# A change to a kernel

A Trainium2 kernel in raw Bass. Each change is traced through the code before it is run; then its result is given, and at the end why.

## The inputs

From the reference program:

~~~python
kernel_name = 'mk_decoder_preln_d1_seqx_r4_4657a9'
~~~

The reference program's inputs, by name, type and shape:

~~~text
x: float32 [8, 256, 512]
ctx_2048: float32 [8, 256, 512]
L0_attn_in_proj_w: float32 [10272, 512]
L0_attn_conv_w: float32 [6144, 1, 4]
L0_attn_conv_b: float32 [6144]
L0_attn_dt_bias: float32 [32]
L0_attn_A_log: float32 [32]
L0_attn_D: float32 [32]
L0_attn_norm_w: float32 [4096]
L0_attn_out_proj_w: float32 [512, 4096]
L0_ffn_gate_up_proj: float32 [4, 512, 1024]
L0_ffn_down_proj: float32 [4, 512, 512]
~~~

## The kernel

This version passes the check below. Parts that the changes do not touch are left out, as marked.

~~~python
from contextlib import ExitStack
import concourse.bass as bass
from concourse import mybir
F32 = mybir.dt.float32
F32R = mybir.dt.float32r
BF16 = mybir.dt.bfloat16
ALU = mybir.AluOpType
ACT = mybir.ActivationFunctionType
AX_X = mybir.AxisListType.X
P = 128
E = 512
KT = E // P
NB, S = 8, 256
TOK = NB * S
# ... lines 15 to 20 left out
HPG = H // G
# ... lines 22 to 25 left out
CTAPS = 4
CP = CTAPS + 1
XH = 8
XD = S // XH
# ... lines 30 to 34 left out
def after(eng, sem, value):
    if isinstance(value, int) and value <= 0:
        return
    eng.wait_ge(sem, value)
def placed(eng, value):
    return value if isinstance(value, int) else eng.snap(value)
def back(g, s, d, n):
    return g + (s - d) // n, (s - d) % n
# ... lines 43 to 76 left out
def prepare(nc, sh, half):
    n = f"p{half}_"
    with ExitStack() as ctx:
        def sb(name, shape, dt):
            return ctx.enter_context(nc.sbuf_tensor(n + name, shape, dt))
        def ps(name):
            return ctx.enter_context(nc.psum_tensor(n + name, [P, 512], F32))
# ... lines 84 to 114 left out
        hi_ok = sh.sem(n + "hi_ready")
# ... lines 116 to 129 left out
        with nc.Block() as block:
# ... lines 131 to 172 left out
            def _(dve):
# ... lines 174 to 206 left out
                dve.tensor_scalar(sh.dt_half[:, :, :].rearrange("p h t -> p t h"), dt[:, :, :], 0.5, None,
                                  ALU.mult).then_inc(dt_ok, 1)
                dve.scalar_tensor_tensor(out=dta[:, :, :], in0=dt[:, :, :], scalar=-1.0,
                                         in1=apos[:, :].unsqueeze(1).broadcast_to([P, HT, H]),
                                         op0=ALU.mult, op1=ALU.mult).then_inc(dta_ok, 1)
# ... lines 212 to 218 left out
                for r in range(3):
# ... lines 220 to 225 left out
                    dve.tensor_scalar(rows[:, 3 + r, SEG_L:SEG_L + HALF], rows[:, r, SEG_R:SEG_R + HALF],
                                      -1.0, None, ALU.mult).then_inc(chain, 1)
# ... lines 228 to 279 left out
def state_inputs(nc, sh, half):
    n = f"b{half}_"
    NC = 2 * NQ
    with ExitStack() as ctx:
        def sb(name, shape, dt):
            return ctx.enter_context(nc.sbuf_tensor(n + name, shape, dt))
        def ps(name):
            return ctx.enter_context(nc.psum_tensor(n + name, [P, 512], F32))
        raw = sb("raw", [P, 2, KT, P], F32)
# ... lines 289 to 312 left out
        with nc.Block() as block:
            @block.sync
            def _(sp):
                def body(g):
                    for i in range(2):
                        at = placed(sp, col(g, i))
                        after(sp, w_lo_ok, 2 * g + i - 1)
                        sp.dma_start(raw[:, i, :, :], winv[:, :, bass.ds(at, P)]).then_inc(w_ld[i], 16)
# ... lines 321 to 367 left out
            def _(act):
                def split(g, i, first):
# ... lines 370 to 373 left out
                    act.activation(w_hi[:, i, :, :], raw[:, i, :, :], ACT.Copy).then_inc(w_hi_ok, 1)
# ... lines 375 to 380 left out
                def copy(g, b, first):
# ... lines 382 to 384 left out
                    act.activation(cbt[:, b, :], prod[b][:, 0:TRI], ACT.Copy).then_inc(out_ok, 1)
                def body(g, first, second=False):
                    for c in range(NC):
# ... lines 388 to 395 left out
                        act.activation(cb[:, c, :], pin[c][:, :], ACT.Identity,
                                       bias=sh.convp[:, bass.ds(j, 1), CTAPS],
                                       scale=sh.convp[:, bass.ds(j, 1), CTAPS - 1]).then_inc(tap_ok, 1)
# ... lines 399 to 413 left out
            def _(dve):
                def gated(g, c):
# ... lines 416 to 418 left out
                    dve.scalar_tensor_tensor(out=o, in0=o, scalar=1.0, in1=cb[:, c, :],
                                             op0=ALU.add, op1=ALU.mult).then_inc(bc_ok, 1)
                def body(g, first):
                    for c in range(NC):
                        j = cpar(g, c // NQ)
                        dve.wait_ge(tap_ok, NC * g + c + 1)
                        for d in range(1, CTAPS):
# ... lines 426 to 428 left out
                            dve.scalar_tensor_tensor(out=o, in0=two(pin[c][:, :])[:, :, 0:S - d],
                                                     scalar=sh.convp[:, bass.ds(j, 1), CTAPS - 1 - d], in1=o,
                                                     op0=ALU.mult, op1=ALU.add).then_inc(conv_ok, 1)
# ... lines 432 to 439 left out
def state_space(nc, sh, half):
    n = f"s{half}_"
    NS = NQ * HPG
    NT = CHUNK // P
    NSTR = 3 * HPG
    RING = 4
# ... lines 446 to 453 left out
    with ExitStack() as ctx:
        def sb(name, shape, dt):
            return ctx.enter_context(nc.sbuf_tensor(n + name, shape, dt))
        def ps(name):
            return ctx.enter_context(nc.psum_tensor(n + name, [P, 512], F32))
        raw = sb("raw", [P, RING, 512], F32)
# ... lines 460 to 481 left out
        sem = lambda name: sh.sem(n + name)
# ... lines 483 to 485 left out
        scaled, hi_ok, lo_ok = sem("o_scaled"), sem("whi_ready"), sem("wlo_ready")
# ... lines 487 to 508 left out
        def known(first, s, d):
            return not first or s >= d
# ... lines 511 to 516 left out
        with nc.Block() as block:
            @block.sync
            def _(sp):
                def load(kind, t, g):
# ... lines 521 to 526 left out
                    if kind == "w":
                        sp.dma_start(raw[:, slot, :].rearrange("p (k c) -> p k c", k=KT),
                                     winv[:, :, bass.ds(at, P)]).then_inc(raw_ld[slot], 16)
                    else:
                        sp.dma_start(raw[:, slot, :], woutv[bass.ds(at, P * E)].rearrange("(p e) -> p e", e=E)).then_inc(
                            raw_ld[slot], 16)
                def load_seg(g, j, first):
# ... lines 534 to 536 left out
                    sp.dma_start(seg[32 * j:32 * j + 6, :],
                                 sh.d_seg[bass.ds(at, 1), :, :].rearrange("h r c -> (h r) c")).then_inc(
# ... lines 539 to 543 left out
                def step(g, s, first=False, last=False, tail=False, swap=False):
# ... lines 545 to 564 left out
            def _(pe):
# ... lines 566 to 604 left out
                def step(g, s, first=False, last=False, tail=False):
# ... lines 606 to 638 left out
                    if known(first, s, 2) and not (tail and s >= 2):
                        g2, s2 = back(g, s, 2, NS)
# ... lines 641 to 654 left out
            def _(act):
                def split(kind, t, g, first):
# ... lines 657 to 659 left out
                    if kind == "w":
# ... lines 661 to 663 left out
                        act.activation(w_hi[:, t, :, :], raw[:, slot, :].rearrange("p (k c) -> p k c", k=KT),
                                       ACT.Copy).then_inc(hi_ok, 1)
                    else:
                        if not first:
                            act.wait_ge(out_ok, NT * NQ * g)
                        act.activation(raw[:, slot, :], raw[:, slot, :], ACT.Copy,
                                       scale=sh.normw[:, bass.ds(HPG * g + t, 1)]).then_inc(scaled, 1)
                        act.wait_ge(scaled, HPG * g + t + 1)
                        act.activation(o_hi[:, t, :], raw[:, slot, :], ACT.Copy).then_inc(hi_ok, 1)
                def step(g, s, first=False, last=False, tail=False):
                    k = NS * g + s
                    if not tail:
# ... lines 676 to 680 left out
                        act.activation(cb[:, :], b_hs[s % 2][:, :], ACT.Identity,
                                       bias=sh.convp[:, bass.ds(j, 1), CTAPS],
                                       scale=sh.convp[:, bass.ds(j, 1), CTAPS - 1]).then_inc(tap_ok, 1)
# ... lines 684 to 687 left out
                    if known(first, s, 1) and not (tail and s >= 1):
# ... lines 689 to 692 left out
                        act.activation(sg[:, s1 % 2, :], b_gate[:, :], ACT.Tanh, scale=0.5).then_inc(gtanh_ok, 1)
# ... lines 694 to 701 left out
                    if known(first, s, 2) and not (tail and s >= 2):
                        g2, s2 = back(g, s, 2, NS)
                        act.wait_ge(h_ok, k - 1)
                        if s2 % HPG == 0 and not first:
                            act.wait_ge(out_ok, NT * (NQ * g2 + s2 // HPG - 1))
                        act.activation(h_hi[:, s2 // HPG, s2 % HPG, :], hf[:, s2 % 2, :], ACT.Copy).then_inc(hhi_ok, 1)
                        if s2 % HPG:
                            if known(first, s, 3):
                                act.wait_ge(sum_ok, k - 2)
                            act.activation(sq[:, :], hf[:, s2 % 2, :], ACT.Square).then_inc(sq_ok, 1)
# ... lines 712 to 715 left out
            def _(pool):
                def split(kind, t, g):
                    i = nth(kind, t, g)
                    pool.wait_ge(hi_ok, i + 1)
# ... lines 720 to 724 left out
                def step(g, s, first=False, last=False, tail=False):
# ... lines 726 to 734 left out
                    if known(first, s, 2) and not (tail and s >= 2):
                        g2, s2 = back(g, s, 2, NS)
                        pool.wait_ge(hhi_ok, k - 1)
                        pool.tensor_tensor(h_lo[:, s2 // HPG, s2 % HPG, :], hf[:, s2 % 2, :],
                                           h_hi[:, s2 // HPG, s2 % HPG, :].bitcast(F32), ALU.subtract).then_inc(
                            hlo_ok, 1)
                        u2, j2 = NQ * g2 + s2 // HPG, s2 % HPG
                        if j2 == 0:
                            if known(first, s, 2 + HPG):
                                pool.wait_ge(var_ok, u2)
                            pool.tensor_tensor(sqsum[:, :], hf[:, s2 % 2, :], hf[:, s2 % 2, :], ALU.mult).then_inc(
                                sum_ok, 1)
                        else:
                            pool.wait_ge(sq_ok, (HPG - 1) * u2 + j2)
                            if known(first, s, 3):
                                pool.wait_ge(sum_ok, k - 2)
                            pool.tensor_tensor(sqsum[:, :], sqsum[:, :], sq[:, :], ALU.add).then_inc(sum_ok, 1)
                for t in range(PRE):
                    split("w", t, 0)
                walk(pool, step, NS, G, 3)
            @block.vector
            def _(dve):
                def add(s, u, i):
# ... lines 758 to 762 left out
                    dve.scalar_tensor_tensor(out=a, in0=b_out[:, :], scalar=rstd[:, i:i + 1], in1=a,
                                             op0=ALU.mult, op1=ALU.add).then_inc(acc_ok, 1)
                def step(g, s, first=False, last=False, tail=False, swap=False):
                    k = NS * g + s
                    if not tail:
                        j = head(g, s)
                        dve.wait_ge(tap_ok, k + 1)
                        for d in range(1, CTAPS):
# ... lines 771 to 773 left out
                            dve.scalar_tensor_tensor(out=o, in0=two(b_hs[s % 2][:, :])[:, :, 0:S - d],
                                                     scalar=sh.convp[:, bass.ds(j, 1), CTAPS - 1 - d], in1=o,
                                                     op0=ALU.mult, op1=ALU.add).then_inc(conv_ok, 1)
                    prev1 = known(first, s, 1) and not (tail and s >= 1)
                    if prev1:
                        g1, s1 = back(g, s, 1, NS)
                        j1, q1 = head(g1, s1), s1 // HPG
                        dve.wait_ge(turn_ok, k)
                        if known(first, s, 3):
                            dve.wait_ge(y_ok, k - 2)
                        dve.tensor_tensor(xt[:, s1 % 2, :, :], b_turn[:, :].rearrange("p (t c) -> p t c", c=P),
                                          sh.dt_half[:, bass.ds(j1, 1), q1 * NT:(q1 + 1) * NT].rearrange(
                                              "p a t -> p (a t)").unsqueeze(2).broadcast_to([P, NT, P]),
                                          ALU.mult).then_inc(xt_ok, 1)
                    if not tail:
                        dve.wait_ge(tanh_ok, k + 1)
                        dve.scalar_tensor_tensor(out=xs[:, s % 4, :], in0=xs[:, s % 4, :], scalar=1.0,
                                                 in1=cb[:, :], op0=ALU.add, op1=ALU.mult).then_inc(xs_ok, 1)
                    for u, i in tiles(EARLY, g, s, first):
                        add(s, u, i)
                    if prev1:
                        dve.wait_ge(gtanh_ok, k)
                        dve.scalar_tensor_tensor(out=sg[:, s1 % 2, :], in0=sg[:, s1 % 2, :], scalar=1.0,
                                                 in1=b_gate[:, :], op0=ALU.add, op1=ALU.mult).then_inc(sg_ok, 1)
                        dve.wait_ge(exp_ok, 2 * k)
                        m = lm[:, s1 % 2, :, :].rearrange("p b c -> p (b c)")
                        dve.tensor_tensor(m, m, cbt[:, s1, :], ALU.mult).then_inc(m_ok, 1)
                    u = stats(g, s, first)
                    if u is not None:
# ... lines 803 to 805 left out
                        dve.tensor_scalar(vare[:, :], b_var, 1.0 / (HPG * P), NORM_EPS, ALU.mult,
                                          ALU.add).then_inc(vare_ok, 1)
                    if known(first, s, 2) and not (tail and s >= 2):
                        g2, s2 = back(g, s, 2, NS)
                        j2 = head(g2, s2)
                        dve.wait_ge(y_ok, k - 1)
                        if known(first, s, 4):
                            dve.wait_ge(hlo_ok, k - 3)
                            dve.wait_ge(sum_ok, k - 3)
                        dve.scalar_tensor_tensor(out=hf[:, s2 % 2, :], in0=xs[:, s2 % 4, :],
                                                 scalar=sh.dskip[:, bass.ds(j2, 1)], in1=b_y[:, :],
                                                 op0=ALU.mult, op1=ALU.add).then_inc(skip_ok, 1)
                        dve.wait_ge(skip_ok, k - 1)
                        dve.wait_ge(sg_ok, k - 1)
                        dve.tensor_tensor(hf[:, s2 % 2, :], hf[:, s2 % 2, :], sg[:, s2 % 2, :],
                                          ALU.mult).then_inc(h_ok, 1)
                    for u, i in tiles(TILES, g, s, first):
                        add(s, u, i)
                    if first or swap:
                        dve.wait_ge(cbt_ld[s], 32 if swap else 16)
                walk(dve, step, NS, G, HPG + 2, swap=SWAP)
def finish(nc, sh, half):
    n = f"f{half}_"
    with ExitStack() as ctx:
        def sb(name, shape, dt):
            return ctx.enter_context(nc.sbuf_tensor(n + name, shape, dt))
# ... lines 832 to 835 left out
        xn = sb("xn", [P, HT, E], F32)
# ... lines 837 to 842 left out
        rows = slice(half * HALF, (half + 1) * HALF)
        with nc.Block() as block:
            @block.sync
            def _(sp):
                sp.dma_start(sh.d_x1[rows, :].rearrange("(t p) e -> p t e", p=P), sh.acc[:, :, :]).then_inc(x1_st, 16)
                for i in range(2):
                    sp.wait_ge(xn_ok, HT // 2 * (i + 1))
                    t = slice(HT // 2 * i, HT // 2 * (i + 1))
# ... lines 851 to 857 left out
                pool.tensor_tensor(rstd[:, :], vare[:, :], sh.neghalf[:, 0:HT], ALU.pow).then_inc(rstd_ok, 1)
            @block.vector
            def _(dve):
                for t in range(HT):
                    dve.bn_stats(stats[:, t, :], sh.acc[:, t, :]).then_inc(stat_ok, 1)
                for t in range(HT):
                    dve.wait_ge(stat_ok, t + 1)
                    dve.bn_aggr(mv[:, t, :], stats[:, t, :]).then_inc(stat_ok, 1)
                dve.wait_ge(stat_ok, 2 * HT)
                dve.tensor_scalar(vare[:, :], mv[:, :, 1], LN_EPS, None, ALU.add).then_inc(vare_ok, 1)
                dve.wait_ge(rstd_ok, 1)
                for t in range(HT):
                    dve.tensor_scalar(xn[:, t, :], sh.acc[:, t, :], mv[:, t, 0:1], rstd[:, t:t + 1],
                                      ALU.subtract, ALU.mult).then_inc(xn_ok, 1)
def walk(eng, step, steps, rounds, tail, swap=None):
    for s in range(steps):
        step(0, s, first=True)
    start = 1
    if swap:
        with eng.Fori(1, swap) as g:
            for s in range(steps):
                step(g, s)
        for s in range(steps):
            step(swap, s, swap=True)
        start = swap + 1
    with eng.Fori(start, rounds - 1) as g:
        for s in range(steps):
            step(g, s)
    for s in range(steps):
        step(rounds - 1, s, last=True)
    for s in range(tail):
        step(rounds, s, tail=True)
def cross_attention(nc, sh):
    n = "x_"
    NS = 4
    ROUNDS = TOK // P // NS
    HH = P // XD
    NM = KT * HH
    PARTS = 3
    PK = PARTS * XD
    LOW = (2, 1)
    SCALE = float(XD) ** -0.5
    with ExitStack() as ctx:
        def sb(name, shape, dt):
# ... lines 902 to 923 stand in the diff
        hi_ok = [sem("q_hi_ready"), sem("k_hi_ready")]
        stack_ok = [sem("q_stack_ready"), sem("k_stack_ready")]
# ... lines 926 to 933 stand in the diff
            return not first or s >= d
        def landed(g, s):
            return 16 * (NS // 2 * g + s // 2 + 1)
        with nc.Block() as block:
            @block.sync
            def _(sp):
                def step(g, s, first=False, last=False, tail=False):
                    k = NS * g + s
                    if not tail:
                        at = placed(sp, k * P)
                        for w in range(2):
                            if known(first, s, 1):
                                sp.wait_ge(stack_ok[w], k)
                            rows = src[w][bass.ds(at, P), :].rearrange("(h p) e -> p h e", p=XD)
                            for c in range(PARTS):
                                sp.dma_start(raw[w][XD * c:XD * (c + 1), :, :], rows).then_inc(raw_ld[w], 16)
                    if known(first, s, 3):
# ... lines 951 to 957 stand in the diff
                        sp.dma_start(vt[:, s1 % 2, :, :], sh.d_ctxT.rearrange("(i p) t -> p i t", p=P)[
# ... lines 959 to 972 stand in the diff
                        elif known(first, s, 1):
                            pool.wait_ge(stack_ok[1], k)
                        else:
                            pool.wait_ge(mrow_set, 1)
                        low = slice(XD * LOW[w], XD * (LOW[w] + 1))
# ... lines 978 to 984 stand in the diff
                    i, j = m // KT, m % KT
                    if m >= 3:
# ... lines 987 to 1009 stand in the diff
                                  stop=(i == KT - 1), tile_position=(0, XD * h))
                def sums(i):
                    for h in range(HH):
                        c = slice(XD * h, XD * (h + 1))
                        mm = pe.matmul(b_sum[c, :], sh.onesf[:, :], pt[:, i, h, :], start=(i == 0),
                                       stop=(i == KT - 1), tile_position=(0, XD * h))
                    mm.then_inc(pv_ok, 1)
                def step(g, s, first=False, last=False, tail=False):
                    k = NS * g + s
                    old = known(first, s, 1)
                    ps = (s - 1) % NS
# ... lines 1021 to 1032 stand in the diff
                            if m % HH == 1 and m > 2 * HH:
                                sums(m // HH - 2)
                    if old:
                        sums(KT - 2)
# ... lines 1037 to 1043 stand in the diff
                    if old:
                        values(k, g, s, first, ps, KT - 1)
                        sums(KT - 1)
                walk(pe, step, NS, ROUNDS, 1)
            @block.scalar
            def _(act):
                def high(w, h, k, s, first):
                    if h == 0:
# ... lines 1052 to 1060 stand in the diff
                            if known(first, s, 2) and h == 0:
                                act.wait_ge(pv_ok, KT * (k - 2) + i + 1)
# ... lines 1063 to 1099 stand in the diff
                        if not tail:
                            i, j = m // KT, m % KT
# ... lines 1102 to 1109 stand in the diff
                            dve.wait_ge(m_ok, k)
                        part = [mrow[:, :, :].rearrange("p j (h c) -> p j h c", c=XD)[:, :, :, r] for r in range(3)]
                        c = NPART * k
                        dve.tensor_scalar(part[0], mx[:, :, :], -1.0, None, ALU.mult).then_inc(part_ok, 1)
                        dve.wait_ge(part_ok, c + 1)
                        dve.scalar_tensor_tensor(out=mrest[:, 0, :, :], in0=mx[:, :, :], scalar=-1.0, in1=part[0],
                                                 op0=ALU.mult, op1=ALU.subtract).then_inc(part_ok, 1)
                        dve.wait_ge(part_ok, c + 2)
                        dve.tensor_copy(part[1], mrest[:, 0, :, :]).then_inc(part_ok, 1)
                        dve.wait_ge(part_ok, c + 3)
                        dve.tensor_tensor(mrest[:, 1, :, :], mrest[:, 0, :, :], part[1], ALU.subtract).then_inc(
# ... lines 1121 to 1126 stand in the diff
    n = "e_"
    NT = TOK // P
    with ExitStack() as ctx:
        def sb(name, shape, dt):
            return ctx.enter_context(nc.sbuf_tensor(n + name, shape, dt))
        stats = sb("stats", [P, NT, 6], F32)
        mv = sb("mv", [P, NT, 2], F32)
        vare = sb("vare", [P, NT], F32)
        rstd = sb("rstd", [P, NT], F32)
        xn = sb("xn", [P, 2, E], F32)
        turned = [ctx.enter_context(nc.psum_tensor(f"{n}turned{i}", [P, 512], F32)) for i in range(2)]
        x_ld = [sh.sem(f"{n}x_loaded{e}") for e in range(NE)]
        stat_ok, vare_ok, rstd_ok = sh.sem(n + "stats_done"), sh.sem(n + "variance_ready"), sh.sem(n + "rstd_ready")
        xn_ok, turn_ok = sh.sem(n + "xn_ready"), sh.sem(n + "turned_ready")
        hi_ok, lo_ok = sh.sem(n + "hi_ready"), sh.sem(n + "lo_ready")
        with nc.Block() as block:
            @block.sync
            def _(sp):
                xv = sh.d_x2.rearrange("(t p e) c -> e p t c", e=NE, p=P)
                for e in range(NE):
                    sp.dma_start(sh.x2[:, e * KT:(e + 1) * KT, :], xv[e]).then_inc(x_ld[e], 16)
            @block.gpsimd
            def _(pool):
                for e in range(NE):
                    pool.wait_ge(vare_ok, e + 1)
                    t = slice(e * KT, (e + 1) * KT)
                    pool.tensor_tensor(rstd[:, t], vare[:, t], sh.neghalf[:, 0:KT], ALU.pow).then_inc(rstd_ok, 1)
            @block.tensor
            def _(pe):
                for t in range(NT):
                    pe.wait_ge(xn_ok, t + 1)
                    after(pe, lo_ok, t - 1)
                    for k in range(KT):
                        mm = pe.transpose(turned[t % 2][:, k * P:(k + 1) * P], xn[:, t % 2, k * P:(k + 1) * P],
                                          sh.ident[:, :])
                    mm.then_inc(turn_ok, 1)
            @block.scalar
            def _(act):
                for t in range(NT):
                    act.wait_ge(turn_ok, t + 1)
                    act.activation(sh.e_hi[:, :, t * P:(t + 1) * P],
                                   turned[t % 2][:, :].rearrange("p (k c) -> p k c", k=KT), ACT.Copy).then_inc(
                        hi_ok, 1)
            @block.vector
            def _(dve):
                def lo(t):
                    dve.wait_ge(hi_ok, t + 1)
# ... lines 1174 to 1176 left out
                for t in range(NT):
                    if t % KT == 0:
# ... lines 1179 to 1186 left out
                        dve.tensor_scalar(vare[:, t:t + KT], mv[:, t:t + KT, 1], LN_EPS, None, ALU.add).then_inc(
                            vare_ok, 1)
                        dve.wait_ge(rstd_ok, e + 1)
                    after(dve, turn_ok, t - 1)
                    dve.tensor_scalar(xn[:, t % 2, :], sh.x2[:, t, :], mv[:, t, 0:1], rstd[:, t:t + 1],
                                      ALU.subtract, ALU.mult).then_inc(xn_ok, 1)
# ... lines 1193 to 1195 left out
def experts(nc, sh):
    n = "m_"
    NS = FI // P
    NSTR = 3 * NS
    with ExitStack() as ctx:
        def sb(name, shape, dt):
            return ctx.enter_context(nc.sbuf_tensor(n + name, shape, dt))
        def ps(name):
            return ctx.enter_context(nc.psum_tensor(n + name, [P, 512], F32))
        sem = lambda name: sh.sem(n + name)
        RING = 4
        raw = sb("raw", [P, RING, 512], F32)
        w_hi = sb("w_hi", [P, 2 * NS, KT, P], F32R)
        w_lo = sb("w_lo", [P, 2 * NS, KT, P], F32R)
        d_hi = sb("d_hi", [P, NS, E], F32R)
        d_lo = sb("d_lo", [P, NS, E], F32R)
# ... lines 1212 to 1216 left out
        b_g = [ps("b_g0"), ps("b_g1")]
        b_u = [ps("b_u0"), ps("b_u1")]
        b_o = [ps("b_o0"), ps("b_o1")]
        raw_ld = [sem(f"raw_loaded{i}") for i in range(RING)]
        hi_ok, lo_ok = sem("whi_ready"), sem("wlo_ready")
# ... lines 1222 to 1224 left out
        o_ok, add_ok, st_ok = sem("out_ready"), sem("added"), sem("stored")
        winv = sh.d_gu.rearrange("e (k p) c -> e p k c", p=P)
        def known(first, s, d):
            return not first or s >= d
        with nc.Block() as block:
            @block.sync
            def _(sp):
                def tile(g, t):
                    i = NSTR * g + t
                    if not isinstance(g, int) or i >= RING:
                        sp.wait_ge(lo_ok, i - RING + 1)
                    if t < 2 * NS:
                        c = (t // 2) * P + (t % 2) * FI
                        sp.dma_start(raw[:, t % RING, :].rearrange("p (k c) -> p k c", k=KT),
                                     winv[bass.ds(g, 1), :, :, c:c + P].rearrange("e p k c -> (e p) k c")).then_inc(
                            raw_ld[t % RING], 16)
                    else:
                        r = (t - 2 * NS) * P
                        sp.dma_start(raw[:, t % RING, :], sh.d_down[bass.ds(g, 1), r:r + P, :].rearrange(
# ... lines 1244 to 1260 left out
            def _(pe):
                def down(g, s):
# ... lines 1263 to 1265 left out
                    for i in range(NS):
                        after(pe, add_ok, NS * g + i - 1)
                        t = slice(i * P, (i + 1) * P)
# ... lines 1269 to 1272 left out
                        mm.then_inc(o_ok, 1)
                def expert(g):
                    for s in range(NS):
                        k = NS * g + s
                        for half, (bank, ok) in enumerate(((b_g, g_ok), (b_u, u_ok))):
                            pe.wait_ge(lo_ok, NSTR * g + 2 * s + half + 1)
                            after(pe, mid_ok, k - 1)
                            w = 2 * s + half
                            for m, (a, b) in enumerate(((w_hi, sh.e_hi), (w_hi, sh.e_lo), (w_lo, sh.e_hi))):
                                for j in range(KT):
                                    mm = pe.matmul(bank[s % 2][:, :], a[:, w, j, :],
                                                   b[:, j, bass.ds(g * CHUNK, CHUNK)],
# ... lines 1285 to 1292 left out
            def _(act):
                def split(g, t):
                    i = NSTR * g + t
                    act.wait_ge(raw_ld[t % RING], 16 * (NSTR // RING * g + t // RING + 1))
                    if t < 2 * NS:
                        if g:
                            act.wait_ge(u_ok if t % 2 else g_ok, NS * (g - 1) + t // 2 + 1)
                        act.activation(w_hi[:, t, :, :], raw[:, t % RING, :].rearrange("p (k c) -> p k c", k=KT),
                                       ACT.Copy).then_inc(hi_ok, 1)
                    else:
                        if g:
                            act.wait_ge(o_ok, NS * g)
                        act.activation(d_hi[:, t - 2 * NS, :], raw[:, t % RING, :], ACT.Copy).then_inc(hi_ok, 1)
                for t in range(2 * NS):
                    split(0, t)
                for g in range(NE):
                    for s in range(NS):
# ... lines 1310 to 1312 left out
                        act.activation(tg[:, :], b_g[s % 2][:, :], ACT.Tanh, scale=0.5).then_inc(tanh_ok, 1)
                        act.wait_ge(mid_ok, k + 1)
                        if g >= 2:
                            act.wait_ge(o_ok, NS * (g - 1))
                        act.activation(i_hi[:, g % 2, s, :], mid[:, s % 2, :], ACT.Copy, scale=0.5).then_inc(
# ... lines 1318 to 1328 left out
            def _(pool):
                for g in range(NE):
                    for t in range(NSTR):
                        pool.wait_ge(hi_ok, NSTR * g + t + 1)
# ... lines 1333 to 1340 left out
            def _(dve):
                def add(g):
                    for i in range(NS):
                        dve.wait_ge(o_ok, NS * g + i + 1)
                        a = sh.x2[:, g * KT + i, :]
                        dve.tensor_tensor(a, b_o[i % 2][:, :], a, ALU.add).then_inc(add_ok, 1)
                for g in range(NE):
                    for s in range(NS):
# ... lines 1349 to 1351 left out
                        dve.scalar_tensor_tensor(out=act_g[:, :], in0=tg[:, :], scalar=1.0, in1=b_g[s % 2][:, :],
                                                 op0=ALU.add, op1=ALU.mult).then_inc(silu_ok, 1)
# ... lines 1354 to 1356 left out
                        dve.tensor_tensor(mid[:, s % 2, :], act_g[:, :], b_u[s % 2][:, :], ALU.mult).then_inc(
# ... lines 1358 to 1365 left out
def program(nc, x, ctx, ctxT, winT, conv, dtb, alog, D, normw, woutT, gu, down, out):
    with ExitStack() as ec:
        sh = Shared()
        taken = []
        def sem(name):
            taken.append(nc.alloc_semaphore(name=name))
            return taken[-1]
# ... lines 1373 to 1377 left out
        sh.sem = sem
        def keep(stack, name, shape, dt):
            return stack.enter_context(nc.sbuf_tensor(name, shape, dt))
        sh.d_x, sh.d_ctx, sh.d_ctxT, sh.d_winT, sh.d_conv = x, ctx, ctxT, winT, conv
        sh.d_dtb, sh.d_alog, sh.d_D, sh.d_normw, sh.d_woutT = dtb, alog, D, normw, woutT
        sh.d_gu, sh.d_down, sh.d_out = gu, down, out
        sh.d_seg = nc.dram_tensor("seg_rows", (H, 6, SEG_W), BF16, kind="Internal").ap()
        sh.d_cbt = nc.dram_tensor("cbt_rows", (G, P, 4 * TRI), F32, kind="Internal").ap()
        sh.d_x1 = nc.dram_tensor("x1_rows", (TOK, E), F32, kind="Internal").ap()
        sh.d_qn = nc.dram_tensor("query_rows", (TOK, E), F32, kind="Internal").ap()
        sh.d_x2 = nc.dram_tensor("x2_rows", (TOK, E), F32, kind="Internal").ap()
        sh.ident = keep(ec, "ident", [P, P], F32)
        sh.ident_b = keep(ec, "ident_b", [P, P], BF16)
        sh.mask = keep(ec, "mask", [P, P], BF16)
        sh.onesf = keep(ec, "onesf", [P, XD], F32)
        sh.ones_b = keep(ec, "ones_b", [P, P], BF16)
        sh.neghalf = keep(ec, "neghalf", [P, HT], F32)
        sh.convp = keep(ec, "convp", [P, (INNER + 2 * G * P) // P, CP], F32)
        sh.normw = keep(ec, "normw", [P, H], F32)
        sh.dskip = keep(ec, "dskip", [P, H], F32)
# ... lines 1398 to 1452 left out
~~~

## The check

Each version is built for the chip and then run in the instruction-level simulator with its race detector on. The run must end, and the outputs must be finite and agree with the reference within bounds. A version can fail by a data race, a semaphore race, a deadlock, NaN or inf, wrong values, a read of memory that it has not written, or a refusal by the build. The simulator fills memory that was never written with NaN and refuses most reads of bytes that still belong to an earlier tile. The race detector takes semaphore waits and drains, with what follows from them, as order. Queue order serves between TensorE's matmuls and transposes, except in the row-tile case below; on another engine it does not order a compute instruction's write after an earlier compute instruction's read, whatever the distance. It also counts as data races, when nothing orders them, two engines on one PSUM bank and 32-partition quadrant, reads included; two matmuls from different row tiles of one tiling mode into one bank and quadrant; and two Pool instructions in which different Q7 cores both read or both write the same 16 partitions, the cores being counted from each operand's start partition. A wait on an engine's compute instruction covers its earlier compute instructions. Most reads of SBUF or PSUM bytes last written under another tensor's name are refused, padding included.

## Change 1, to the kernel above

~~~diff
--- before.py
+++ after.py
@@ -902,22 +902,23 @@
             return ctx.enter_context(nc.sbuf_tensor(n + name, shape, dt))
         sem = lambda name: sh.sem(n + name)
         raw = [sb("raw_q", [PK, HH, E], F32), sb("raw_k", [PK, HH, E], F32)]
-        stack = [sb("stack_q", [PK, NS, HH, E], F32R), sb("stack_k", [PK, NS, HH, E], F32R)]
+        stack = [sb("stack_q", [P, NS, HH, E], F32R), sb("stack_k", [P, NS, HH, E], F32R)]
         vt = sb("vt", [P, 2, KT, P], F32)
         x1 = sb("x1", [P, 2, E], F32)
         pt = sb("pt", [P, KT, HH, E], F32)
         mx = sb("mx", [P, KT, HH], F32)
         mrest = sb("mrest", [P, 2, KT, HH], F32)
         mrow = sb("mrow", [P, KT, P], BF16)
-        nm = sb("nm", [P, 2, E], BF16)
+        ssum = sb("ssum", [P, E], F32)
         rsum = sb("rsum", [P, E], F32)
+        pv = sb("pv", [P, E], F32)
         o = sb("o", [P, 2, E], F32)
         b_s = [ctx.enter_context(nc.psum_tensor(f"{n}b_s{i}", [P, 512], F32)) for i in range(3)]
         b_t = [ctx.enter_context(nc.psum_tensor(f"{n}b_t{i}", [P, 512], F32)) for i in range(2)]
         b_m = ctx.enter_context(nc.psum_tensor(n + "b_m", [P, KT, P], BF16))
         b_pv = ctx.enter_context(nc.psum_tensor(n + "b_pv", [P, 512], F32))
         b_sum = ctx.enter_context(nc.psum_tensor(n + "b_sum", [P, 512], F32))
-        mrow_set = sem("max_rows_cleared")
+        mrow_set, ones_set = sem("max_rows_cleared"), sem("stack_ones_set")
         raw_ld = [sem("raw_q_loaded"), sem("raw_k_loaded")]
         v_ld = [sem("v_loaded0"), sem("v_loaded1")]
         x1_ld = [sem("x1_loaded0"), sem("x1_loaded1")]
@@ -926,8 +927,10 @@
         s_ok, max_ok, part_ok = sem("scores_ready"), sem("maxima_ready"), sem("max_part_chain")
         m_ok, nm_ok = sem("max_turned"), sem("max_rows_ready")
         t_ok, exp_ok, pv_ok = sem("scores_t_ready"), sem("exp_ready"), sem("pv_ready")
-        recip_ok, scaled_ok, o_ok, o_st = sem("sums_inverted"), sem("values_scaled"), sem("o_ready"), \
-            [sem("o_stored0"), sem("o_stored1")]
+        read_ok, recip_ok, scaled_ok, o_ok = sem("values_read"), sem("sums_inverted"), sem("values_scaled"), \
+            sem("o_ready")
+        o_st = sem("o_stored")
+        NREC = 8
         NPART = 5
         src = [sh.d_qn, sh.d_ctx]
         def known(first, s, d):
@@ -951,7 +954,7 @@
                         g3, s3 = back(g, s, 3, NS)
                         to = placed(sp, (NS * g3 + s3) * P)
                         sp.wait_ge(o_ok, k - 2)
-                        sp.dma_start(sh.d_x2[bass.ds(to, P), :], o[:, s3 % 2, :]).then_inc(o_st[s3 % 2], 16)
+                        sp.dma_start(sh.d_x2[bass.ds(to, P), :], o[:, s3 % 2, :]).then_inc(o_st, 16)
                     if known(first, s, 1) and not (tail and s >= 1):
                         g1, s1 = back(g, s, 1, NS)
                         of = placed(sp, (NS * g1 + s1) * P)
@@ -959,14 +962,30 @@
                             :, :, bass.ds(of, P)]).then_inc(v_ld[s1 % 2], 16)
                         sp.dma_start(x1[:, s1 % 2, :], sh.d_x1[bass.ds(of, P), :]).then_inc(x1_ld[s1 % 2], 16)
                 walk(sp, step, NS, ROUNDS, 3)
-                for i in range(2):
-                    sp.wait_ge(o_st[i], 16 * (NS // 2 * ROUNDS))
+                sp.wait_ge(o_st, 16 * NS * ROUNDS)
             @block.gpsimd
             def _(pool):
                 pool.memset(mrow[:, :, :], 0.0).then_inc(mrow_set, 1)
+                def scale(g, s, k, first):
+                    g3, s3 = back(g, s, 3, NS)
+                    p3 = s3 % 2
+                    pool.wait_ge(recip_ok, NREC * (k - 2))
+                    after(pool, o_st, 16 * (k - 3))
+                    pool.tensor_tensor(o[:, p3, :], pv[:, :], rsum[:, :], ALU.mult).then_inc(scaled_ok, 1)
+                    pool.wait_ge(scaled_ok, k - 2)
+                    pool.wait_ge(x1_ld[p3], landed(g3, s3))
+                    pool.tensor_tensor(o[:, p3, :], o[:, p3, :], x1[:, p3, :], ALU.add).then_inc(o_ok, 1)
                 def step(g, s, first=False, last=False, tail=False):
                     k = NS * g + s
+                    if tail:
+                        pool.wait_ge(stack_ok[1], NS * ROUNDS)
+                        scale(g, s, k, first)
+                        return
                     for w in range(2):
+                        if w and known(first, s, 3):
+                            pool.wait_ge(stack_ok[0], k + 1)
+                            scale(g, s, k, first)
+                            pool.wait_ge(o_ok, k - 2)
                         pool.wait_ge(hi_ok[w], HH * (k + 1))
                         if w:
                             pool.wait_ge(stack_ok[0], k + 1)
@@ -978,7 +997,7 @@
                         st = stack[w][low, s, :, :]
                         pool.tensor_tensor(st, raw[w][low, :, :], st.bitcast(F32), ALU.subtract).then_inc(
                             stack_ok[w], 1)
-                walk(pool, step, NS, ROUNDS, 0)
+                walk(pool, step, NS, ROUNDS, 3)
             @block.tensor
             def _(pe):
                 def maxima(k, s, first, m):
@@ -987,23 +1006,23 @@
                         pe.wait_ge(max_ok, NM * k + m - 2)
                     elif m == 0 and known(first, s, 1):
                         pe.wait_ge(max_ok, NM * k)
-                    pe.matmul(b_s[m % 3][:, :], stack[0][:, s, i, j * P:(j + 1) * P], stack[1][:, s, i, :],
+                    pe.matmul(b_s[m % 3][:, :], stack[0][0:PK, s, i, j * P:(j + 1) * P], stack[1][0:PK, s, i, :],
                               start=True, stop=True).then_inc(s_ok, 1)
                 def scores(k, s, first, ps, m):
                     i, h = m // HH, m % HH
+                    if i == 0:
+                        pe.wait_ge(nm_ok, HH * (k - 1) + h + 1)
                     if known(first, s, 2) or m >= 2:
                         pe.wait_ge(exp_ok, NM * (k - 1) + m - 1)
                     pe.matmul(b_t[m % 2][:, :], stack[1][:, ps, h, i * P:(i + 1) * P], stack[0][:, ps, h, :],
-                              start=True, stop=False)
-                    pe.matmul(b_t[m % 2][:, :], sh.ones_b[XD * h:XD * (h + 1), :],
-                              nm[XD * h:XD * (h + 1), ps % 2, :], start=False, stop=True).then_inc(t_ok, 1)
+                              start=True, stop=True).then_inc(t_ok, 1)
                 def values(k, g, s, first, ps, i):
                     pe.wait_ge(exp_ok, NM * (k - 1) + HH * (i + 1))
                     if i == 0:
                         g1, s1 = back(g, s, 1, NS)
                         pe.wait_ge(v_ld[s1 % 2], landed(g1, s1))
                         if known(first, s, 2):
-                            pe.wait_ge(scaled_ok, k - 1)
+                            pe.wait_ge(read_ok, 2 * (k - 1))
                     for h in range(HH):
                         c = slice(XD * h, XD * (h + 1))
                         pe.matmul(b_pv[c, :], vt[:, ps % 2, i, c], pt[:, i, h, :], start=(i == 0),
@@ -1021,12 +1040,12 @@
                     if not tail:
                         for w in range(2):
                             pe.wait_ge(stack_ok[w], k + 1)
+                        if first and s == 0:
+                            pe.wait_ge(ones_set, 1)
                     for m in range(NM):
                         if not tail:
                             maxima(k, s, first, m)
                         if old:
-                            if m == 0:
-                                pe.wait_ge(nm_ok, k)
                             scores(k, s, first, ps, m)
                             if m % HH == HH - 1 and m > HH:
                                 values(k, g, s, first, ps, m // HH - 1)
@@ -1037,7 +1056,7 @@
                     if not tail:
                         pe.wait_ge(part_ok, NPART * (k + 1))
                         if known(first, s, 1):
-                            pe.wait_ge(nm_ok, k)
+                            pe.wait_ge(nm_ok, HH * k)
                         for j in range(KT):
                             mm = pe.transpose(b_m[:, j, :], mrow[:, j, :], sh.ident_b[:, :])
                         mm.then_inc(m_ok, 1)
@@ -1052,9 +1071,18 @@
                         act.wait_ge(raw_ld[w], 16 * PARTS * (k + 1))
                         if known(first, s, NS):
                             act.wait_ge(t_ok, NM * (k - NS + 1))
-                    act.activation(stack[w][:, s % NS, h, :], raw[w][:, h, :], ACT.Copy).then_inc(hi_ok[w], 1)
+                    act.activation(stack[w][0:PK, s % NS, h, :], raw[w][:, h, :], ACT.Copy).then_inc(hi_ok[w], 1)
+                def readout(k):
+                    act.wait_ge(pv_ok, KT * (k - 1))
+                    if not isinstance(k, int) or k > 2:
+                        act.wait_ge(scaled_ok, k - 2)
+                    act.activation(ssum[:, :], b_sum[:, :], ACT.Copy).then_inc(read_ok, 1)
+                    act.activation(pv[:, :], b_pv[:, :], ACT.Copy).then_inc(read_ok, 1)
                 def step(g, s, first=False, last=False, tail=False):
                     k = NS * g + s
+                    if tail and s == 1:
+                        readout(k)
+                        return
                     for m in range(NM):
                         i, h = m // HH, m % HH
                         if known(first, s, 1):
@@ -1063,37 +1091,26 @@
                             act.wait_ge(t_ok, NM * (k - 1) + m + 1)
                             act.activation(pt[:, i, h, :], b_t[m % 2][:, :], ACT.Exp, scale=SCALE).then_inc(
                                 exp_ok, 1)
+                        if m == 0 and known(first, s, 2):
+                            readout(k)
                         if m % 2 and not tail and not (last and s == NS - 1):
                             high(m // (NM // 2), m // 2 % HH, k + 1, s + 1, first)
                     if not tail:
                         act.wait_ge(m_ok, k + 1)
-                        if known(first, s, 2):
-                            act.wait_ge(t_ok, NM * (k - 1))
-                        act.activation(nm[:, s % 2, :], b_m[:, :, :].rearrange("p j c -> p (j c)"),
-                                       ACT.Copy).then_inc(nm_ok, 1)
+                        for h in range(HH):
+                            act.activation(stack[0][PK:, s, h, :], b_m[XD * h:XD * (h + 1), :, :].rearrange(
+                                "p j c -> p (j c)"), ACT.Copy).then_inc(nm_ok, 1)
                 for w in range(2):
                     for h in range(HH):
                         high(w, h, 0, 0, True)
-                walk(act, step, NS, ROUNDS, 1)
+                walk(act, step, NS, ROUNDS, 2)
             @block.vector
             def _(dve):
-                def scale(g, s, k, first, part):
-                    g2, s2 = back(g, s, 2, NS)
-                    p2 = s2 % 2
-                    if part < KT:
-                        if part == 0:
-                            dve.wait_ge(pv_ok, KT * (k - 1))
-                        c = slice(part * P, (part + 1) * P)
-                        dve.reciprocal(rsum[:, c], b_sum[:, c]).then_inc(recip_ok, 1)
-                    elif part == KT:
-                        dve.wait_ge(recip_ok, KT * (k - 1))
-                        if not first:
-                            dve.wait_ge(o_st[p2], landed(g - 1, s))
-                        dve.tensor_tensor(o[:, p2, :], b_pv[:, :], rsum[:, :], ALU.mult).then_inc(scaled_ok, 1)
-                    elif part == KT + 1:
-                        dve.wait_ge(scaled_ok, k - 1)
-                        dve.wait_ge(x1_ld[p2], landed(g2, s2))
-                        dve.tensor_tensor(o[:, p2, :], o[:, p2, :], x1[:, p2, :], ALU.add).then_inc(o_ok, 1)
+                def invert(k, piece):
+                    if piece == 0:
+                        dve.wait_ge(read_ok, 2 * k - 3)
+                    c = slice(piece * E // NREC, (piece + 1) * E // NREC)
+                    dve.reciprocal(rsum[:, c], ssum[:, c]).then_inc(recip_ok, 1)
                 def step(g, s, first=False, last=False, tail=False):
                     k = NS * g + s
                     for m in range(NM):
@@ -1102,8 +1119,8 @@
                             dve.wait_ge(s_ok, NM * k + m + 1)
                             dve.tensor_reduce(mx[:, j, i:i + 1], b_s[m % 3][:, :], AX_X, ALU.max).then_inc(
                                 max_ok, 1)
-                        if known(first, s, 2):
-                            scale(g, s, k, first, m)
+                        if known(first, s, 2) and 1 <= m <= NREC:
+                            invert(k, m - 1)
                     if not tail:
                         dve.wait_ge(max_ok, NM * (k + 1))
                         if known(first, s, 1):
@@ -1121,6 +1138,7 @@
                             part_ok, 1)
                         dve.wait_ge(part_ok, c + 4)
                         dve.tensor_copy(part[2], mrest[:, 1, :, :]).then_inc(part_ok, 1)
+                dve.memset(stack[1][PK:, :, :, :].bitcast(F32), 1.0).then_inc(ones_set, 1)
                 dve.wait_ge(mrow_set, 1)
                 walk(dve, step, NS, ROUNDS, 2)
 def expert_inputs(nc, sh):
~~~

### Trace

1. The hunks in order.
 - Allocations: `stack` grows from 96 to 128 partitions, `nm` goes, and `ssum` and `pv` (2 KiB each) arrive. `ones_set` is new.
 - Semaphores: `read_ok` is new, one `o_st` replaces two, and NREC=8.
 - SP: stores count on the single `o_st`.
 - Pool: `scale` is new (pv*rsum, then +x1). It sits between the two low splits, and the tail is 3.
 - PE: maxima use 0:PK, and scores become one K=128 matmul. The `nm_ok` counts are now by HH, and values wait on `read_ok`.
 - ACT: `readout` copies b_sum to ssum and b_pv to pv, maxima rows go to `stack[0][PK:]`, and the tail is 2.
 - DVE: `invert` runs in 8 pieces of 64 columns, and a memset writes `stack[1][PK:]`.
 - Constants: HH=4, KT=4, NM=16, PK=96, NS=4, ROUNDS=4, so tiles run 0..15.

2. Space. `nm` was 2*512*2 = 2048 B and `ssum`+`pv` are 4096 B, so growth is 2 KiB per partition. The extra partitions of `stack` cost nothing, since a smaller tensor's bytes are reserved on all partitions anyway. The whole total cannot be formed from the printed lines.

3. Does the folded score give the same value? `mrow[:, j, 32h+r]` holds the three bf16 parts of -max and is zero elsewhere. After the transpose, b_m rows 32h..32h+31 hold those parts plus zeros. They go to `stack[0][96:128, s, h, :]`, and `stack[1][96:128]` is 1.0. The K=128 product therefore adds the sum of the parts, which is -max per query. The zeros come from the memset of all of mrow. The value agrees.

4. Operands. ACT reads 32 partitions of a bf16 PSUM tile starting at 32h and writes SBUF from partition 96. Reads of any aligned dtype are allowed. The ones are written through `.bitcast(F32)` while PE reads F32R. 1.0 is exact, and the name stays `stack_k`. Whether a builder check objects to that producer dtype is not settled by the printed lines, and the Trainium skill does not say.

5. First use of the ones. DVE increments `ones_set` before its walk, and PE does `wait_ge(ones_set, 1)` in the first step, ahead of all scores. Closed.

6. Rows of `stack[0]`. Step k writes h=0..3, which takes `nm_ok` to 4(k+1). In step k+1 scores with i==0 wait for HH*k+h+1, the exact copy. For reuse of slot s at step k, ACT earlier passed the `t_ok` wait of `high` for that slot (NM*(k-NS+1)), which covers tile k-4. Transposes wait for `nm_ok` HH*k before rewriting b_m. This holds.

7. `read_ok` counting. Readout(2) gives 1 and 2. In general readout(k) gives 2k-3 after ssum and 2k-2 after pv. PE `values` at step k waits for 2(k-1), so both banks have been read before the new group. `invert(k,0)` waits for 2k-3, the ssum copy only. That is right for ssum, but pv is not covered there.

8. Reuse of the single buffers. Readout(k) waits `scaled_ok` >= k-2. Scale(3) makes 1, so scale(k) makes k-2, the multiply of tile k-3. That multiply had waited `recip_ok` >= 8(k-2), so ssum has been read too. Writes of ssum, pv and, through `read_ok`, rsum follow their old readers.

9. Pool against Pool. Low splits use partitions 64..95 (w=0) and 32..63 (w=1) with cores counted from their start, while scale covers 128. Scale waits `stack_ok[0]` k+1 before and `o_ok` k-2 after. The next w=0, in step k+1, waits `stack_ok[1]` >= k+1. The tail waits `stack_ok[1]` >= 16, and consecutive scales have equal core maps. Nothing conflicts.

10. Deadlock. Scale(k) needs invert(k-1), the hi of tile k (ACT step k-1), raw tile k (SP step k, issued ahead of its `o_ok` wait) and the store of tile k-4 (SP step k-1). PE step k then needs `stack_ok[1]` k+1, and ACT readout(k) needs scale(k). All point backward. Final counts: recip 8*16=128, o_ok 16, o_st 256. No cycle.

11. `o` and x1. Scale(k) waits `o_st` >= 16(k-3), every store issued by then, so a partial count cannot mislead. SP overwrites vt and x1 slots only after `o_ok` k-2, which covers tile k-3, the old user of that slot.

12. What orders Pool's read of `pv` after ACT's write? Scale(k) reads the pv that readout(k-1) wrote, whose increment is 2k-4 = 2(k-2). Pool never waits on `read_ok`. It waits `recip_ok` >= 8(k-2), whose inverts waited only for 2(k-1)-3 = 2k-5, the ssum copy just ahead of it.
 - Trip k=3: Pool has waited `stack_ok[0]` >= 4, after `hi_ok[0]` >= 16. That is the tile 3 split, issued in ACT step 2 at m=1,3,5,7, after readout(2) at m=0. A wait on it covers the pv copy.
 - Trip k=9: the same, hi of tile 9 comes in ACT step 8 after readout(8). Ordered.

13. Tail s=0, k=16 reads pv of readout(15). Splits of step 15 are suppressed by `last and s == NS - 1`, so hi gives nothing. The last invert piece of step 15 comes at DVE m=8, after `s_ok` for maxima(15,8). PE issued that after scores m=7, which waited `exp_ok` >= 16*14+6. That is the exp at m=5 on ACT, later than readout(15). Ordered by this longer path.

14. Tail s=1, k=17 reads pv of readout(16), increment 30. Pool waits:
 - `stack_ok[1]` >= 16 is old.
 - `recip_ok` >= 120 comes from invert(16). In the DVE tail there are no maxima and no `s_ok` waits, only `read_ok` >= 29.
 - `o_st` >= 224 is the store of tile 13, from scale(16).

 None passes increment 30. PE does wait for 30 in values, but no later PE signal reaches DVE, Pool or SP before this read. Nothing orders ACT's write of `pv` before Pool's read.

15. Tail s=2, k=18 has the same hole. ACT readout(17) makes 31 with ssum and 32 with pv. DVE waits for 31, Pool waits `recip_ok` >= 128 and `o_st` >= 240, and nobody waits for 32. Eight reciprocals probably take longer than the copy, so the values may come out right. Elapsed time is not order to the detector, however.

16. Weighing. The steady loop is ordered by the hi splits, and the drain of the pipeline loses that cover. The missing edge exists on every schedule, for `pv` at k=17 and k=18. The F32R memset is a lesser doubt at build. The forecast is a data race between ACT's `activation(pv[:, :], b_pv...)` and Pool's `tensor_tensor(o[:, p3, :], pv[:, :], rsum[:, :], ALU.mult)` in the tail.

Verdict before the run: it fails with a data race (chance of passing: 8 in 100).

### Result

The version failed with a data race.

~~~text
RaceCondition: Single-core race (core 0)
READ(x_pv) without proper synchronization with prior op WRITE(x_pv) which is Activation instruction #1833, but this READ is only synchronized with Activation instructions through #1832.
Prior Instruction I-14676 : ACT Activation out=[dt.float32@x_pv_set:[[512, 128], [1, 512]]] in=[dt.float32@x_b_pv_set:[[512, 128], [1, 512]], 0, 1, 0] func=ActivationFunctionType.Copy  update:S[x_values_read]++1
[cut]
~~~

## Trying a fix

Step 14 found it. `WRITE(x_pv)` is Activation #1833, the pv copy; the read is synchronised only through #1832, consistent with the ssum increment. The reader is cut. `scale` must itself wait for `read_ok` 2(k-2), which also covers step 15, without delaying the inverts.

~~~diff
--- before.py
+++ after.py
@@ -971,4 +971,5 @@
                     p3 = s3 % 2
                     pool.wait_ge(recip_ok, NREC * (k - 2))
+                    pool.wait_ge(read_ok, 2 * (k - 2))
                     after(pool, o_st, 16 * (k - 3))
                     pool.tensor_tensor(o[:, p3, :], pv[:, :], rsum[:, :], ALU.mult).then_inc(scaled_ok, 1)
~~~

Readout(k-1) ends at increment 2k-4, so the added wait covers the `pv` copy at every trip: 2 at k=3, 30 at k=17, 32 at k=18. Readout(k-1) itself needs only scale(k-1), so no cycle arises. Only ACT increments `read_ok`, so uncounted increments follow the counted ones. No space is added. The remaining risk is a second fault that the race report hid, such as wrong values or something in left-out lines. Chance of passing: 89 in 100.

The patched version passed the check.

The run confirms the wait in `scale`; the patched version was not run on a chip. This cures the fault: the wait names exactly the `pv` copy being read, so it gives up no part of the change and no permissible overlap. The forecast's "Readout(k-1) itself needs only scale(k-1)" is false: `readout` also waits for `pv_ok` at KT*(k-2), and at k=3 it waits for no `scaled_ok`. Neither wait makes a cycle.

## Why change 1 failed

The deciding rule comes from the check: a wait on an engine's compute instruction covers its earlier compute instructions, not later ones. Before the change no `pv` buffer existed. DVE read `b_pv` itself, behind its own `pv_ok` wait, so no copy by a third engine stood between the matmuls and the multiply. The Trainium skill's architecture page says that engines run in parallel and synchronize only through semaphores, so the hazard is real on a chip; stale values there are possible, not certain.

The trace in hindsight. The forecast was right. Steps 14 and 15 decided it, by comparing the counts that Pool's chain guarantees with those that the `pv` copy needs; steps 12 and 13 hold in showing why earlier trips are covered. The patched version passed, which settles for the build and the simulator step 4's doubt about the `bitcast(F32)` memset and step 2's open space total, and agrees with the value, count and deadlock checks of steps 3 and 6 to 11. Step 15's remark that the reciprocals probably outlast the copy is a guess that no run timed.

To carry over. When one engine makes two copies under one counting semaphore and a third engine reads the second copy after waiting on the consumer of the first, check that its own chain reaches the second copy, through that copy's count or through a later compute instruction or drain of the copying engine. Check the tail trips of the pipeline separately, where waits that covered the read by accident fall away.
